# A change to a kernel

A Trainium2 kernel in raw Bass. Each change is traced through the code before it is run; then its result is given, and at the end why.

## The inputs

The reference program's inputs, by name, type and shape:

~~~text
L0_attn_a_hidden_states: float32 [2, 2048, 256]
L0_attn_a_Wq: float32 [256, 256]
L0_attn_a_Wk: float32 [256, 256]
L0_attn_a_Wv: float32 [256, 256]
L0_attn_a_Wc: float32 [256, 256]
L0_attn_a_terrace_mix: float32 [64]
L0_attn_a_index_decays: float32 [16, 64]
L0_attn_a_mega_decays: float32 [16]
L0_attn_b_w_gate: float32 [256, 4]
L0_attn_b_w_q: float32 [256, 128]
L0_attn_b_w_k: float32 [4, 256, 128]
L0_attn_b_w_v: float32 [4, 256, 256]
L0_attn_b_w_gk1: float32 [4, 256, 16]
L0_attn_b_w_gk2: float32 [4, 16, 128]
L0_attn_b_b_gk: float32 [4, 128]
L0_attn_b_w_ks: float32 [256, 128]
L0_attn_b_w_vs: float32 [256, 256]
L0_attn_b_w_gk1s: float32 [256, 16]
L0_attn_b_w_gk2s: float32 [16, 128]
L0_attn_b_b_gks: float32 [128]
L0_attn_b_w_g: float32 [256, 256]
L0_attn_b_w_o: float32 [256, 256]
L0_attn_b_norm_w: float32 [64]
L0_ffn_gate_w: float32 [16, 256]
L0_ffn_w_gate: float32 [16, 256, 128]
L0_ffn_w_up: float32 [16, 256, 128]
L0_ffn_w_down: float32 [16, 128, 256]
L0_ffn_ws_gate: float32 [256, 128]
L0_ffn_ws_up: float32 [256, 128]
L0_ffn_ws_down: float32 [128, 256]
~~~

## The kernel

This version passes the check below. Parts that the changes do not touch are left out, as marked.

~~~python
import numpy as np
import concourse.bass as bass
from concourse import mybir
from contextlib import ExitStack
F32 = mybir.dt.float32
BF16 = mybir.dt.bfloat16
U32 = mybir.dt.uint32
ALU = mybir.AluOpType
ACT = mybir.ActivationFunctionType
AX = mybir.AxisListType
ds = bass.ds
P = 128
B, L, D = 2, 2048, 256
T = B * L
KC = D // P
NT = L // P
LN_EPS = 1e-5
H, DH, SEG = 16, 16, 64
R = L // SEG
HH = H // 2
# ... lines 21 to 27 stand in the diff
SLOTS = 6
class Mem:
    def __init__(self, nc, ctx, tag):
        self.nc, self.ctx, self.tag = nc, ctx, tag
        self.sems = []
        ctx.callback(self.clear)
    def sb(self, name, shape, dt=F32):
        return self.ctx.enter_context(self.nc.sbuf_tensor(self.tag + name, shape, dt))
    def ps(self, name, shape, dt=F32):
        return self.ctx.enter_context(self.nc.psum_tensor(self.tag + name, shape, dt))
    def sem(self, name):
        self.sems.append(self.nc.alloc_semaphore(self.tag + name))
        return self.sems[-1]
    def clear(self):
        self.nc.clear_and_free_semaphores(self.sems)
        self.nc.all_engine_barrier()
def wait_here(eng, sem, value, passed):
    eng.wait_ge(sem, value)
    eng.sem_inc(passed, 1)
def rows(dram, at, tiles):
    return dram[ds(at, tiles * P), :].rearrange("(t p) n -> p t n", p=P)
def make_identity(pool, ident, made):
    pool.memset(ident[:, :], 0.0).then_inc(made, 1)
    pool.wait_ge(made, 1)
    pool.affine_select(out=ident[:, :], in_=ident[:, :], compare_op=ALU.not_equal, fill=1.0, base=0,
                       pattern=[[-1, P]], channel_multiplier=1).then_inc(made, 1)
def phase_project(nc, x, wq, wk, wv, q_parts, k_parts, q_full, k_tok, v_tok):
    with ExitStack() as ctx:
        m = Mem(nc, ctx, "pj_")
        G = 4
        W = G * P
        NS = T // W
        NSB = L // W
        ORDER = (2, 3, 0, 1)
        ident = m.sb("ident", [P, P])
        wqk_s = m.sb("wqk", [P, 2, KC, D])
        wv_s = m.sb("wv", [P, KC, D])
        x_s = m.sb("x", [P, NS, G, D])
        stats, mv = m.sb("stats", [P, NS, G, 6]), m.sb("mv", [P, NS, G, 2])
        std, rstd, nbias = m.sb("std", [P, NS, G]), m.sb("rstd", [P, NS, G]), m.sb("nbias", [P, NS, G])
        eps = m.sb("eps", [P, 1])
        hn = m.sb("hn", [P, G, D])
        hT = m.sb("hT", [P, 2, KC, W])
        full = m.sb("full", [P, 2, 4, W])
        part = m.sb("part", [P, 2, 4, 3, W], BF16)
        rest = m.sb("rest", [P, 2, 4, W])
        kk, vv = m.sb("kk", [P, B, H, NT * DH]), m.sb("vv", [P, B, H, NT * EV])
        p_T = [m.ps(f"T{k}", [P, W]) for k in range(KC)]
        p_qk = [m.ps(f"qk{j}", [P, W]) for j in range(3)]
        p_v = m.ps("v", [P, 2, D])
        p_k = [m.ps(f"k{j}", [P, 2, D]) for j in range(2)]
        w_in, made, ones_set = m.sem("w_in"), m.sem("made"), m.sem("ones_set")
        x_in = [m.sem(f"x_in{n}") for n in range(NS)]
        s_stat, s_var, s_std, s_rstd, s_nb, s_hn = (m.sem(k) for k in ("stat", "var", "std", "rstd", "nbias", "hn"))
        s_T, s_hT, s_qk, s_full = (m.sem(k) for k in ("T", "hT", "qk", "full"))
        s_v, s_vv, s_kT, s_kk = (m.sem(k) for k in ("v", "vv", "kT", "kk"))
        s_c0, s_r, s_c1, s_p2 = (m.sem(k) for k in ("cast0", "rest", "cast1", "part2"))
        g_r, g_p2 = m.sem("pool_rest"), m.sem("pool_part2")
        stored = [m.sem(f"stored{u}") for u in range(2)]
        tok_out = m.sem("tok_out")
        block = ctx.enter_context(nc.Block())
        @block.sync
        def _(sp):
            for n in range(NS):
                sp.dma_start(x_s[:, n, :, :], x[n * W:(n + 1) * W, :].rearrange("(t p) d -> p t d", p=P)
                             ).then_inc(x_in[n], 16)
                if n == 0:
                    sp.dma_start(wqk_s[:, 1, :, :], wk).then_inc(w_in, 16)
                    sp.dma_start(wqk_s[:, 0, :, :], wq).then_inc(w_in, 16)
                    sp.dma_start(wv_s[:, :, :], wv).then_inc(w_in, 16)
            for n in range(NS):
                b, st, u = n // NSB, n % NSB, n % 2
                for i, j in enumerate(ORDER):
                    dst, half = (q_parts, k_parts)[j // 2], j % 2 * P
                    if j < 2:
                        sp.wait_ge(s_full, 4 * n + i + 1)
                        sp.dma_start(q_full[half:half + P, n * W:(n + 1) * W], full[:, u, j, :]).then_inc(stored[u], 16)
                        sp.wait_ge(g_p2, 2 * n + j + 1)
                        sp.wait_ge(s_c1, 4 * n + i + 1)
                    else:
                        sp.wait_ge(s_p2, 2 * n + j - 1)
                    sp.dma_start(dst[:, b * D + half:b * D + half + P, st * W:(st + 1) * W].rearrange("s p t -> p s t"),
                                 part[:, u, j, :, :]).then_inc(stored[u], 16)
                if st % 2:
                    t0, t1 = (st - 1) * G, (st + 1) * G
                    sp.wait_ge(s_vv, 2 * n + 2)
                    sp.wait_ge(s_kk, 2 * n + 2)
                    sp.dma_start(v_tok[b * H:(b + 1) * H, :, t0 * EV:t1 * EV].rearrange("h p n -> p h n"),
                                 vv[:, b, :, t0 * EV:t1 * EV]).then_inc(tok_out, 16)
                    sp.dma_start(k_tok[b * H:(b + 1) * H, :, t0 * DH:t1 * DH].rearrange("h p n -> p h n"),
                                 kk[:, b, :, t0 * DH:t1 * DH]).then_inc(tok_out, 16)
            sp.wait_ge(tok_out, NS * 16)
            for u in range(2):
                sp.wait_ge(stored[u], NS // 2 * 6 * 16)
        @block.gpsimd
        def _(pool):
            pool.memset(eps[:, :], LN_EPS).then_inc(made, 1)
            pool.memset(ident[:, :], 0.0).then_inc(made, 1)
# ... lines 126 to 133 stand in the diff
                    pool.wait_ge(s_c0, 4 * n + j + 3)
                    pool.tensor_tensor(rest[:, u, j, :], full[:, u, j, :], part[:, u, j, 0, :], ALU.subtract).then_inc(g_r, 1)
                for j in range(2):
                    pool.wait_ge(s_c1, 4 * n + j + 3)
                    pool.tensor_tensor(part[:, u, j, 2, :], rest[:, u, j, :], part[:, u, j, 1, :], ALU.subtract).then_inc(g_p2, 1)
        @block.vector
        def _(dve):
            def stats_of(n):
                dve.wait_ge(x_in[n], 16)
                for t in range(G):
                    nc.vector.bn_stats(stats[:, n, t, :], x_s[:, n, t, :]).then_inc(s_stat, 1)
                dve.wait_ge(s_stat, (n + 1) * G)
                for t in range(G):
                    nc.vector.bn_aggr(mv[:, n, t, :], stats[:, n, t, :]).then_inc(s_var, 1)
            def scale_of(n):
                dve.wait_ge(s_std, n + 1)
                nc.vector.reciprocal(rstd[:, n, :], std[:, n, :]).then_inc(s_rstd, 1)
                dve.wait_ge(s_rstd, n + 1)
                nc.vector.scalar_tensor_tensor(nbias[:, n, :], mv[:, n, :, 0], -1.0, rstd[:, n, :], ALU.mult,
                                               ALU.mult).then_inc(s_nb, 1)
            stats_of(0)
            scale_of(0)
            stats_of(1)
            scale_of(1)
            for n in range(NS):
                u = n % 2
                if n >= 2:
                    dve.wait_ge(stored[u], n // 2 * 6 * 16)
                for i, j in ((0, 2), (1, 3)):
                    dve.wait_ge(s_full, 4 * n + i + 1)
                    nc.vector.tensor_copy(part[:, u, j, 0, :], full[:, u, j, :]).then_inc(s_c0, 1)
                for i, j in ((0, 2), (1, 3)):
                    dve.wait_ge(s_c0, 4 * n + i + 1)
                    nc.vector.tensor_tensor(rest[:, u, j, :], full[:, u, j, :], part[:, u, j, 0, :], ALU.subtract
                                            ).then_inc(s_r, 1)
                for i, j in ((0, 2), (1, 3)):
                    dve.wait_ge(s_r, 2 * n + i + 1)
                    nc.vector.tensor_copy(part[:, u, j, 1, :], rest[:, u, j, :]).then_inc(s_c1, 1)
                for i, j in ((2, 0), (3, 1)):
                    dve.wait_ge(s_full, 4 * n + i + 1)
                    nc.vector.tensor_copy(part[:, u, j, 0, :], full[:, u, j, :]).then_inc(s_c0, 1)
                for i, j in ((0, 2), (1, 3)):
                    dve.wait_ge(s_c1, 4 * n + i + 1)
                    nc.vector.tensor_tensor(part[:, u, j, 2, :], rest[:, u, j, :], part[:, u, j, 1, :], ALU.subtract
                                            ).then_inc(s_p2, 1)
                if n + 2 < NS:
                    stats_of(n + 2)
                for i, j in ((2, 0), (3, 1)):
                    dve.wait_ge(g_r, 2 * n + j + 1)
                    nc.vector.tensor_copy(part[:, u, j, 1, :], rest[:, u, j, :]).then_inc(s_c1, 1)
                if n + 2 < NS:
                    scale_of(n + 2)
        @block.scalar
        def _(act):
            act.wait_ge(made, 1)
            def deviation(n):
                act.wait_ge(s_var, (n + 1) * G)
                nc.scalar.activation(std[:, n, :], mv[:, n, :, 1], ACT.Sqrt, bias=eps[:, 0:1]).then_inc(s_std, 1)
            def normalise(n):
                act.wait_ge(s_nb, n + 1)
                if n:
                    act.wait_ge(s_T, n * KC)
                for t in range(G):
                    ins = nc.scalar.activation(hn[:, t, :], x_s[:, n, t, :], ACT.Identity, bias=nbias[:, n, t:t + 1],
                                               scale=rstd[:, n, t:t + 1])
                ins.then_inc(s_hn, 1)
            def keep_turned(n):
                for k in range(KC):
                    act.wait_ge(s_T, n * KC + k + 1)
                    if n >= 2 and k == 0:
                        act.wait_ge(s_v, 2 * (n - 2) + 2)
                    nc.scalar.copy(hT[:, n % 2, k, :], p_T[k][:, :]).then_inc(s_hT, 1)
            def keep_full(n, i):
                j = ORDER[i]
                act.wait_ge(s_qk, 4 * n + i + 1)
                if n >= 2 and i == 0:
                    act.wait_ge(stored[n % 2], n // 2 * 6 * 16)
                    act.wait_ge(s_kT, 2 * (n - 2) + 2)
                nc.scalar.activation(full[:, n % 2, j, :], p_qk[(4 * n + i) % 3][:, :], ACT.Copy,
                                     scale=-SCALE if j < 2 else 1.0).then_inc(s_full, 1)
            def keep_v(n, i):
# ... lines 215 to 221 stand in the diff
                b, t0 = n // NSB, n % NSB * G + 2 * i
                act.wait_ge(s_kT, 2 * n + i + 1)
                nc.scalar.copy(kk[:, b, :, :].rearrange("p h (t e) -> p t h e", e=DH)[:, t0:t0 + 2, :, :],
                               p_k[i][:, :, :].rearrange("p t (h e) -> p t h e", h=H)).then_inc(s_kk, 1)
            deviation(0)
            normalise(0)
            deviation(1)
            keep_turned(0)
            for n in range(NS):
                keep_full(n, 0)
                keep_full(n, 1)
                if n + 1 < NS:
                    normalise(n + 1)
                keep_full(n, 2)
                keep_full(n, 3)
                keep_v(n, 0)
                if n + 1 < NS:
                    keep_turned(n + 1)
                if n + 2 < NS:
                    deviation(n + 2)
                keep_v(n, 1)
                keep_k(n, 0)
                keep_k(n, 1)
        @block.tensor
        def _(pe):
            pe.wait_ge(made, 3)
            def turn(n):
                pe.wait_ge(s_hn, n + 1)
                if n:
                    pe.wait_ge(s_hT, n * KC)
                for k in range(KC):
                    for t in range(G):
                        ins = nc.tensor.transpose(p_T[k][:, t * P:(t + 1) * P], hn[:, t, k * P:(k + 1) * P], ident[:, :])
                    ins.then_inc(s_T, 1)
            def dims(n, i):
                j, v = ORDER[i], 4 * n + i
                if v >= 3:
                    pe.wait_ge(s_full, v - 2)
                for k in range(KC):
                    ins = nc.tensor.matmul(p_qk[v % 3][:, :], wqk_s[:, j // 2, k, j % 2 * P:(j % 2 + 1) * P],
                                           hT[:, n % 2, k, :], start=(k == 0), stop=(k == KC - 1))
                ins.then_inc(s_qk, 1)
            def values(n, i):
                if n or i:
                    pe.wait_ge(s_vv, 2 * n + i)
                for t in range(2):
                    at = (2 * i + t) * P
                    for k in range(KC):
                        ins = nc.tensor.matmul(p_v[:, t, :], hT[:, n % 2, k, at:at + P], wv_s[:, k, :], start=(k == 0),
                                               stop=(k == KC - 1))
                ins.then_inc(s_v, 1)
            def turn_keys(n, i):
                pe.wait_ge(s_full, 4 * n + 2)
# ... lines 275 to 295 left out
NQ = 4
KK = 3
QUADS = [(i, 7 - i, 8 + i, NT - 1 - i) for i in range(NQ)]
MISSING = 3.0e38
def phase_attend(nc, q_parts, k_parts, k_tok, v_tok, terrace_mix, index_decays, mega_decays, Y, kv_dram, x, q_full, wc, kvc,
                 q0, x0, wc_s):
    with ExitStack() as ctx:
        m = Mem(nc, ctx, "at_")
        TW = SEG + P
        KVW = DH * DH + 1
# ... lines 306 to 315 left out
        def unit(g, k):
            return g // NQ * UH + first[g % NQ] + k
        def unit_end(g):
            return unit(g, 0) + 1 + len(units[g % NQ])
# ... lines 320 to 322 left out
        mask32 = m.sb("mask32", [P, TW])
        mask = m.sb("mask", [P, 2, 2 * TW], BF16)
# ... lines 325 to 329 left out
        sq, sk = m.sb("sq", [SLOTS * DH, 2, L], BF16), m.sb("sk", [SLOTS * DH, 2, L], BF16)
        kh = m.sb("kh", [P, 2, NT * DH])
        vh, vs = m.sb("vh", [P, 2, NT * EV]), m.sb("vs", [P, 2, NT * EV])
        kvo = m.sb("kvo", [P, NT, KVW])
        E = m.sb("E", [P, P * NT * (NT - 1) // 2 + 4 * P])
        Tt = m.sb("Tt", [P, NQ, NQ, TW])
        TTs = m.sb("TTs", [P, 2, NQ * P])
        mn, rs = m.sb("mn", [P, NQ, NQ, KK]), m.sb("rs", [P, NQ, NQ, KK])
# ... lines 338 to 344 left out
        kvr, kvn = m.sb("kvr", [P, KVW]), m.sb("kvn", [R, 2, DH * DH])
        den, rden = m.sb("den", [R, 1]), m.sb("rden", [R, 1])
        S = [m.ps(f"S{j}", [P, CH]) for j in range(NS_B)]
# ... lines 348 to 354 left out
        s_S, s_mn, s_E = m.sem("S_written"), m.sem("minima"), m.sem("E_done")
        s_top, s_diff, s_f = m.sem("top"), m.sem("diff"), m.sem("f")
        s_ds, s_w, s_c2 = m.sem("diag_sums"), m.sem("weights"), m.sem("c2")
# ... lines 358 to 365 left out
        def _(sp):
            for u in range(2):
                sp.dma_start(tmix[u * SEG:(u + 1) * SEG, :], terrace_mix).then_inc(cin, 16)
                sp.dma_start(dec[u * SEG:(u + 1) * SEG, :], index_decays).then_inc(cin, 16)
            sp.dma_start(lam_raw[:, :], mega_decays.to_broadcast([R, H])).then_inc(cin, 16)
            def load_qk(n):
                u, slot = n % 2, 0
                for lo, hi in Q_PARTS:
                    for part in range(lo, hi):
                        sp.dma_start(sq[slot * DH:(slot + 1) * DH, u, :],
                                     q_parts[part, n * DH:(n + 1) * DH, :]).then_inc(qk_in[u], 16)
                        slot += 1
                slot = 0
                for part, reps in enumerate(K_REPS):
                    for _ in range(reps):
                        sp.dma_start(sk[slot * DH:(slot + 1) * DH, u, :],
                                     k_parts[part, n * DH:(n + 1) * DH, :]).then_inc(qk_in[u], 16)
                        slot += 1
            def load_kv(n):
# ... lines 385 to 387 left out
                sp.dma_start(vs[0:SEG, u, EV:NT * EV], v_tok[n, SEG:P, 0:(NT - 1) * EV]).then_inc(kv_in[u], 16)
                sp.dma_start(vs[SEG:P, u, :], v_tok[n, 0:SEG, :]).then_inc(kv_in[u], 16)
# ... lines 390 to 395 left out
            for n in range(NHEAD):
                if n + 2 < NHEAD:
                    sp.wait_ge(s_S, (n + 1) * UH)
                    load_qk(n + 2)
                    sp.wait_ge(s_O, (n + 1) * NQ)
                    sp.wait_ge(s_kvo, n + 1)
                    load_kv(n + 2)
                sp.wait_ge(s_kvn, n + 1)
                sp.dma_start(kv_dram[n, :, :, :].rearrange("d r e -> r d e"),
                             kvn[:, n % 2, :].rearrange("r (d e) -> r d e", d=DH)).then_inc(kv_out[n % 2], 16)
                if n == H + 1:
                    for u in range(2):
                        sp.wait_ge(kv_out[u], 16 * (n // 2 + 1))
                    sp.dma_start(kvc[:, :, :, :], kv_dram[0:H, :, :, :].rearrange("(j h) d r e -> (h d) j r e", j=KC)
                                 ).then_inc(ahead, 16)
                    sp.dma_start(q0[:, :, :], q_full[:, 0:4 * P].rearrange("(k p) t -> p k t", k=KC)).then_inc(ahead, 16)
                    sp.dma_start(x0[:, :, :], rows(x, 0, 4)).then_inc(ahead, 16)
                    sp.dma_start(wc_s[:, :, :], wc).then_inc(ahead, 16)
            sp.wait_ge(ahead, 64)
            for u in range(2):
                sp.wait_ge(kv_out[u], 16 * (NHEAD // 2))
        @block.gpsimd
        def _(pool):
            make_identity(pool, ident, made)
            pool.memset(mask32[:, :], 0.0).then_inc(made, 1)
            pool.wait_ge(made, 3)
            pool.affine_select(out=mask32[:, :], in_=mask32[:, :], compare_op=ALU.is_ge, fill=MASKED, base=SEG,
                               pattern=[[-1, TW]], channel_multiplier=1).then_inc(made, 1)
            pool.wait_ge(made, 4)
            pool.memset(mask32[SEG:P, 0:SEG], MASKED).then_inc(made, 1)
            pool.wait_ge(made, 5)
            pool.memset(eid[:, :, :], 0.0).then_inc(made, 1)
            pool.wait_ge(made, 6)
            pool.iota(gap_i[:, :], pattern=[[1, R]], base=-1, channel_multiplier=-1).then_inc(made, 1)
            pool.wait_ge(made, 7)
            pool.tensor_copy(identb[:, :], ident[:, :]).then_inc(made, 1)
            for z in range(2):
                ins = pool.tensor_copy(mask[:, z, :].rearrange("p (s c) -> p s c", s=2),
                                       mask32[:, :].unsqueeze(1).to_broadcast([P, 2, TW]))
            ins.then_inc(made, 1)
            pool.wait_ge(made, 9)
            pool.memset(mask[:, 1, 0:SEG], MASKED).then_inc(made, 1)
            pool.memset(mn[:, :, :, :], MISSING)
            pool.memset(rs[:, :, :, :], 0.0)
            pool.memset(kvo[:, :, DH * DH:KVW], 1.0)
            pool.memset(c2[:, :, :, :, :], 0.0).then_inc(s_ready, 1)
            pool.wait_ge(s_ready, 1)
            pool.memset(vs[0:SEG, :, 0:EV], 0.0).then_inc(s_ready, 1)
            pool.wait_ge(s_ready, 2)
            pool.wait_ge(cdone, 3 + H)
            pool.affine_select(out=decay[0:R, :, :], in_=decay[0:R, :, :], compare_op=ALU.is_gt, fill=0.0, base=0,
                               pattern=[[0, H], [1, R]], channel_multiplier=-1).then_inc(made, 1)
            def differences(g):
                pool.wait_ge(s_top, g + 1)
                pool.tensor_tensor(diff[:, g % 2, :, :], mn[:, g % NQ, :, :],
                                   top[:, g % 2, :].unsqueeze(2).to_broadcast([P, NQ, KK]), ALU.subtract
                                   ).then_inc(s_diff, 1)
# ... lines 453 to 459 stand in the diff
                pool.wait_ge(s_w, 3 * g + 2)
                pool.tensor_tensor(tot[:, g % 2, :], tot2[:, :], fr[:, :, 2], ALU.add).then_inc(s_tot, 1)
                pool.wait_ge(s_inv, g + 1)
                pool.tensor_tensor(fi[:, :, :], f[:, q, :, :], inv[:, g % 2, :].unsqueeze(2).to_broadcast([P, NQ, KK]),
                                   ALU.mult).then_inc(s_w, 1)
                pool.wait_ge(s_w, 3 * g + 3)
                if g >= 2:
                    pool.wait_ge(s_P, g - 1)
                h = g // NQ % H
                pool.tensor_tensor(c2[:, g % 2, :, :, PAD:PAD + 2],
                                   fi[:, :, :].unsqueeze(3).to_broadcast([P, NQ, KK, 2]),
                                   eid[:, h, :].unsqueeze(1).unsqueeze(1).to_broadcast([P, NQ, KK, 2]),
                                   ALU.mult).then_inc(s_c2, 1)
            def products(n, t0, t1):
                u = n % 2
                if t0 == 0:
                    pool.wait_ge(kv_in[u], (n // 2 + 1) * KV_LOADS)
                    if n:
                        pool.wait_ge(s_KV, n)
                k3 = kh[:, u, :].rearrange("p (t d) -> p t d", t=NT)
                v3 = vh[:, u, :].rearrange("p (t e) -> p t e", t=NT)
                for t in range(t0, t1):
                    ins = pool.tensor_tensor(kvo[:, t, 0:DH * DH].rearrange("p (d e) -> p d e", d=DH),
                                             k3[:, t, :].unsqueeze(2).to_broadcast([P, DH, DH]),
                                             v3[:, t, 0:DH].unsqueeze(1).to_broadcast([P, DH, DH]), ALU.mult)
                if t1 == NT:
                    ins.then_inc(s_kvo, 1)
# ... lines 487 to 499 stand in the diff
        @block.scalar
        def _(act):
            act.wait_ge(cin, 80)
            act.wait_ge(made, 7)
            nc.scalar.activation(tw[:, :], tmix[:, :], ACT.Sigmoid).then_inc(cdone, 1)
            for u in range(2):
                nc.scalar.activation(eid[u * SEG:(u + 1) * SEG, :, u], dec[u * SEG:(u + 1) * SEG, :],
                                     ACT.Exp).then_inc(cdone, 1)
            act.wait_ge(s_lam, 2)
            for h in range(H):
                nc.scalar.activation(decay[0:R, h, :], gap[:, :], ACT.Exp, scale=lam[:, h:h + 1]).then_inc(cdone, 1)
            act.wait_ge(s_ready, 2)
            def window_exps(g):
                q = g % NQ
                v = unit(g, 0)
                if g >= NQ:
                    act.wait_ge(s_P, g - NQ + 1)
                act.wait_ge(s_mn, v + 1)
                for s in range(NQ):
                    at = s // 2 * CW + s % 2 * TW
                    ins = nc.scalar.activation(Tt[:, q, s, :], S[v % NS_B][:, at:at + TW], ACT.Exp,
                                               bias=mn[:, q, s, 0:1], scale=-1.0)
                ins.then_inc(s_E, 1)
            def exps(g, k):
                q = g % NQ
                v = unit(g, k)
                s, j, c0, w = units[q][k - 1]
                at = e_at[QUADS[q][s]] + c0
                act.wait_ge(s_mn, v + 1)
                nc.scalar.activation(E[:, at:at + w], S[v % NS_B][:, 0:w], ACT.Exp, bias=mn[:, q, s, 1 + j:2 + j],
                                     scale=-1.0, accum_out=rs[:, q, s, 1 + j:2 + j]).then_inc(s_E, 1)
            def factors(g):
                act.wait_ge(s_diff, g + 1)
                nc.scalar.activation(f[:, g % NQ, :, :], diff[:, g % 2, :, :], ACT.Exp, scale=-1.0).then_inc(s_f, 1)
            def keep_pcs(n):
                act.wait_ge(s_P, (n + 1) * NQ)
                if n:
                    act.wait_ge(s_pT, n)
                nc.scalar.copy(pcs_s[:, :], pcs[:, :]).then_inc(s_pc, 1)
            def keep_pcsT(n):
                act.wait_ge(s_pT, n + 1)
                if n:
                    act.wait_ge(s_KV, n)
                nc.scalar.copy(pcsT[:, :], M[:, :]).then_inc(s_pTs, 1)
            def keep_kvr(n):
                act.wait_ge(s_KV, n + 1)
                if n:
                    act.wait_ge(s_K2, n)
                nc.scalar.copy(kvr[:, :], M[:, 0:KVW]).then_inc(s_kvr, 1)
            window_exps(0)
            for k in range(1, 1 + len(units[0])):
                exps(0, k)
            for g in range(NG):
                n, q = divmod(g, NQ)
                if g + 1 < NG:
                    window_exps(g + 1)
                    last = len(units[(g + 1) % NQ])
                    for k in range(1, 1 + last):
                        exps(g + 1, k)
                        if k == 1:
                            factors(g)
                        if n and k == 4 and q == 0:
                            keep_pcs(n - 1)
                        if n and k == 5 and q == 1:
                            keep_pcsT(n - 1)
                        if n and k == 5 and q == 2:
                            keep_kvr(n - 1)
            factors(NG - 1)
            keep_pcs(NHEAD - 1)
            keep_pcsT(NHEAD - 1)
            keep_kvr(NHEAD - 1)
        @block.vector
        def _(dve):
            dve.wait_ge(cin, 80)
            dve.wait_ge(made, 7)
            nc.vector.tensor_scalar(lam[:, :], lam_raw[:, :], float(SEG), float(np.log(2.0)), ALU.mult,
                                    ALU.min).then_inc(s_lam, 1)
            nc.vector.tensor_scalar(gap[:, :], gap_i[:, :], 0.0, None, ALU.max).then_inc(s_lam, 1)
            dve.wait_ge(cdone, 1)
            dve.wait_ge(s_ready, 2)
            def window_minima(g):
                v = unit(g, 0)
                dve.wait_ge(s_S, v + 1)
                nc.vector.tensor_reduce(
                    mn[:, g % NQ, :, 0].rearrange("p (b s) -> p b s", b=2),
                    S[v % NS_B][:, :].rearrange("p (b c) -> p b c", b=2)[:, :, 0:2 * TW].rearrange(
                        "p b (s c) -> p b s c", s=2), AX.X, ALU.min).then_inc(s_mn, 1)
            def minima(g, k):
                q = g % NQ
                v = unit(g, k)
# ... lines 590 to 598 stand in the diff
                nc.vector.tensor_reduce(top[:, g % 2, :], mn[:, q, :, :], AX.X, ALU.min).then_inc(s_top, 1)
            def inverses(g):
                dve.wait_ge(s_tot, g + 1)
                nc.vector.reciprocal(inv[:, g % 2, :], tot[:, g % 2, :]).then_inc(s_inv, 1)
            def keep_transposed(g):
                dve.wait_ge(s_TT, 2 * g + 2)
                if g >= 2:
                    dve.wait_ge(s_O, g - 1)
                nc.vector.tensor_copy(TTs[:, g % 2, :], M[:, :]).then_inc(s_TTs, 1)
            def outputs(g):
                n, q = divmod(g, NQ)
# ... lines 610 to 615 stand in the diff
                    ins = nc.vector.scalar_tensor_tensor(
                        Y[:, b * NT + c * 8 + q:b * NT + c * 8 + 8 - q:7 - 2 * q, h * DH:(h + 1) * DH], o[:, 2 * c:2 * c + 2, 0:DH], tw[:, 0:1],
                        inv_t[:, g % 2, 2 * c:2 * c + 2].unsqueeze(2).to_broadcast([P, 2, DH]), ALU.mult, ALU.mult)
                ins.then_inc(s_Y, 1)
            def normalise(n):
                u = n % 2
                dve.wait_ge(s_K2, n + 1)
                nc.vector.tensor_scalar(den[:, :], M[0:R, DH * DH:KVW], NOISE_EPS, None, ALU.add).then_inc(s_den, 1)
                dve.wait_ge(s_den, 2 * n + 1)
                nc.vector.reciprocal(rden[:, :], den[:, :]).then_inc(s_den, 1)
                dve.wait_ge(s_den, 2 * n + 2)
                if n >= 2:
                    dve.wait_ge(kv_out[u], n // 2 * 16)
                nc.vector.tensor_scalar(kvn[:, u, :], M[0:R, 0:DH * DH], rden[:, 0:1], None, ALU.mult).then_inc(s_kvn, 1)
            window_minima(0)
# ... lines 631 to 643 stand in the diff
                window_minima(g + 1)
                for k in range(1, 1 + len(units[(g + 1) % NQ])):
                    minima(g + 1, k)
# ... lines 647 to 658 stand in the diff
            pe.wait_ge(made, 10)
            def window(g):
                n, q = divmod(g, NQ)
                u, v = n % 2, unit(g, 0)
                if q == 0:
                    pe.wait_ge(qk_in[u], (n // 2 + 1) * QK_LOADS)
                if v >= NS_B:
                    pe.wait_ge(s_E, v - NS_B + 1)
                for b in range(2):
                    nc.tensor.matmul(S[v % NS_B][:, b * CW:b * CW + 2 * TW], identb[:, :],
                                     mask[:, 1 if q == 0 and b == 0 else 0, :], start=True, stop=True)
                    for s in range(2 * b, 2 * b + 2):
                        t = QUADS[q][s]
                        lo = 0 if t else SEG
                        at = b * CW + s % 2 * TW
                        ins = nc.tensor.matmul(S[v % NS_B][:, at + lo:at + TW], sq[:, u, t * P:(t + 1) * P],
                                               sk[:, u, t * P - SEG + lo:(t + 1) * P], start=False, stop=True,
                                               skip_group_check=True)
                ins.then_inc(s_S, 1)
            def scores(g, k):
                n, q = divmod(g, NQ)
                u, v = n % 2, unit(g, k)
                s, j, c0, w = units[q][k - 1]
                t = QUADS[q][s]
                if v >= NS_B:
                    pe.wait_ge(s_E, v - NS_B + 1)
                for c in range(0, w, CW):
                    cw = min(CW, w - c)
                    ins = nc.tensor.matmul(S[v % NS_B][:, c:c + cw], sq[:, u, t * P:(t + 1) * P],
                                           sk[:, u, c0 + c:c0 + c + cw], start=True, stop=True)
                ins.then_inc(s_S, 1)
            def transposes(g, e):
                q = g % NQ
                if e == 0:
                    pe.wait_ge(s_E, unit(g, 0) + 1)
                    if g:
                        pe.wait_ge(s_Y, g)
                    if g >= NQ and q == 2:
                        pe.wait_ge(s_pTs, g // NQ)
                    if g >= NQ and q == 3:
                        pe.wait_ge(s_kvr, g // NQ)
                    if g >= 2 * NQ and q == 0:
                        pe.wait_ge(s_kvn, g // NQ - 1)
                else:
                    pe.wait_ge(s_TT, 2 * g + 1)
                half = slice(e * SEG, (e + 1) * SEG)
                for s in range(NQ):
                    ins = nc.tensor.transpose(M[:, s * P + e * SEG:s * P + (e + 1) * SEG],
                                              Tt[half, q, s, e * SEG:e * SEG + P], ident[half, half])
                ins.then_inc(s_TT, 1)
            def values(g):
                n, q = divmod(g, NQ)
                u = n % 2
                if q == 0:
                    pe.wait_ge(kv_in[u], (n // 2 + 1) * KV_LOADS)
                pe.wait_ge(s_TTs, g + 1)
                for s, t in enumerate(QUADS[q]):
                    for e, v in enumerate((vs, vh)):
                        ins = nc.tensor.matmul(M[e * SEG:(e + 1) * SEG, s * EV:(s + 1) * EV],
                                               TTs[:, g % 2, s * P + e * SEG:s * P + (e + 1) * SEG],
                                               v[:, u, t * EV:(t + 1) * EV], start=True, stop=True)
# ... lines 720 to 726 left out
            def sums(g, s, parts):
# ... lines 728 to 734 left out
                if 0 in parts:
                    ins = add_to(t % 4, (t // 4 * P, t // 4 * P + P), c2[:, g % 2, s, 0, PAD - 2 * t:PAD - 2 * t + R],
                                 Tt[:, q, s, SEG:TW].unsqueeze(1), n)
# ... lines 738 to 810 left out
def phase_merge(nc, x, q_full, Y, kvc, q0, x0, wc_s, kv_dram, terrace_mix, hx, K):
    with ExitStack() as ctx:
# ... lines 813 to 816 left out
        SS = W // SEG
# ... lines 818 to 820 left out
        own = m.sb("own", [P, HH, DH])
        kvc1 = m.sb("kvc1", [P, KC, R, DH])
        qs, x_s = m.sb("qT", [P, KC, T - LW]), m.sb("x", [P, (T - LW) // P, D])
        state = m.sb("state", [P, 2, KC, SS, HH, DH])
# ... lines 825 to 837 left out
        def queries(n, k, t, s):
            at = n * W + t * P + s * SEG
            return q0[:, k, at:at + SEG] if at < LW else qs[:, k, at - LW:at - LW + SEG]
# ... lines 841 to 843 left out
        def _(sp):
            for u in range(2):
                sp.dma_start(tmix[u * SEG:(u + 1) * SEG, :], terrace_mix).then_inc(cin, 16)
# ... lines 847 to 855 left out
        def _(pool):
            pool.memset(own[:, :, :], 1.0).then_inc(made, 1)
            pool.wait_ge(made, 1)
            pool.affine_select(out=own[:, :, :], in_=own[:, :, :], compare_op=ALU.is_ge, fill=0.0, base=0,
                               pattern=[[-DH, HH], [0, DH]], channel_multiplier=1).then_inc(made, 1)
            pool.wait_ge(made, 2)
            pool.affine_select(out=own[:, :, :], in_=own[:, :, :], compare_op=ALU.is_ge, fill=0.0, base=DH - 1,
                               pattern=[[DH, HH], [0, DH]], channel_multiplier=-1).then_inc(made, 1)
# ... lines 864 to 879 left out
            for n in range(NS):
                b, r0 = n * W // L, n * W % L // SEG
# ... lines 882 to 886 left out
                for j in range(KC):
                    pool.tensor_tensor(out=state[:, n % 2, j, :, :, :],
                                       in0=src[:, j, r0:r0 + SS, :].unsqueeze(2).to_broadcast([P, SS, HH, DH]),
                                       in1=own[:, :, :].unsqueeze(1).to_broadcast([P, SS, HH, DH]), op=ALU.mult
# ... lines 891 to 945 left out
        def _(pe):
            def outputs(n):
                if n >= 2 and n % 2 == 0:
                    pe.wait_ge(q_in[n // 2], 16)
                pe.wait_ge(s_state, KC * (n + 1))
                if n >= 2:
                    pe.wait_ge(s_y, n - 1)
                for t in range(G):
                    for j in range(KC):
                        for s in range(2):
                            ins = nc.tensor.matmul(lin[n % 2][s * SEG:(s + 1) * SEG, t * D + j * P:t * D + (j + 1) * P],
                                                   queries(n, j, t, s),
                                                   state[:, n % 2, j, 2 * t + s, :, :].rearrange("p h e -> p (h e)"),
                                                   start=True, stop=True)
                ins.then_inc(s_lin, 1)
# ... lines 961 to 980 left out
            outputs(0)
            outputs(1)
            turn(0)
            for n in range(NS):
                if n + 2 < NS:
                    outputs(n + 2)
# ... lines 987 to 998 left out
def phase_moe(nc, acc, tw, gate, w_gu, w_down, xs, yb, memory_rows, x_out, tag, hx, K):
    with ExitStack() as ctx:
# ... lines 1001 to 1038 left out
        before, step_at = m.sb("before", [P, NE]), m.sb("step_at", [P, NE])
# ... lines 1040 to 1213 left out
        def _(dve):
# ... lines 1215 to 1236 left out
            for n in range(NS):
# ... lines 1238 to 1270 left out
                nc.vector.tensor_reduce(here[:, :], sel[:, :, :].rearrange("p g e -> p e g"), AX.X, ALU.add
# ... lines 1272 to 1282 left out
                nc.vector.tensor_reduce(slot_f[:, :, :], mine[:, :, :, :], AX.X, ALU.add).then_inc(s_chain, 1)
# ... lines 1284 to 1305 left out
            nc.vector.tensor_reduce(pe_j[:, :], before[:, :], AX.X, ALU.add).then_inc(s_spread, 1)
            nc.vector.tensor_tensor(step_at[:, :], step_at[:, :], before[:, :], ALU.mult).then_inc(s_spread, 1)
            dve.wait_ge(s_spread, 3)
            nc.vector.tensor_reduce(row_j[:, :], step_at[:, :], AX.X, ALU.add).then_inc(s_spread, 1)
# ... lines 1310 to 1484 left out
def phase_route(nc, acc, tw_f, yb, w_gate, gx, hT_dram, tw_dram, weights, w_gk1t, w_gk2, w12):
    with ExitStack() as ctx:
# ... lines 1487 to 1533 left out
        def _(sp):
# ... lines 1535 to 1548 left out
            for n in range(NS):
# ... lines 1550 to 1555 left out
                if n == 2:
                    sp.dma_start(w1t[:, :, :], w_gk1t).then_inc(low_in, 16)
                    sp.dma_start(w2[:, :, :], w_gk2).then_inc(low_in, 16)
                    for to, src in weights:
# ... lines 1560 to 1565 left out
            sp.wait_ge(weights_in, len(weights) * 16)
# ... lines 1567 to 1641 left out
        def _(dve):
# ... lines 1643 to 1666 left out
            for n in range(NS):
# ... lines 1668 to 1671 left out
                nc.vector.tensor_reduce(mx[:, :], logit, AX.X, ALU.max).then_inc(s_chain, 1)
# ... lines 1673 to 1678 left out
                nc.vector.tensor_reduce(esum[:, :], ex[:, :, :], AX.X, ALU.add).then_inc(s_chain, 1)
# ... lines 1680 to 1707 left out
                if n != NS // B - 1:
                    nc.vector.tensor_reduce(here[:, :], sel[:, :, :].rearrange("p g e -> p e g"), AX.X, ALU.add
# ... lines 1710 to 1726 left out
                nc.vector.tensor_reduce(slot_f[:, :, :], mine[:, :, :, :], AX.X, ALU.add).then_inc(s_tw, 1)
# ... lines 1728 to 1788 left out
def phase_gla(nc, gx, hT_dram, wq, wk, wv, w12, bg, yb, o_dram, ident, later, won, wo, nw):
    with ExitStack() as ctx:
        m = Mem(nc, ctx, "gl_")
        U = 4
        UP = U * P
# ... lines 1794 to 1799 left out
        BASE, TOP = 0, len(BLOCKS) + 1
# ... lines 1801 to 1816 left out
        X, Y = m.sb("X", [P, 2, TOP + 1, UP]), m.sb("Y", [P, 2, TOP + 1, UP])
# ... lines 1818 to 1827 left out
        S = m.ps("S", [P, GH, 512])
# ... lines 1829 to 1988 left out
        def _(act):
# ... lines 1990 to 2028 left out
            def carry(a, levels):
                z = a % 2
                for i in levels:
# ... lines 2032 to 2039 left out
                    x0 = X[:, z, l, :].rearrange("p (n r) -> p n r", r=2 * s)
                    x1 = X[:, z, l + 1, :].rearrange("p (n r) -> p n r", r=2 * s)
# ... lines 2042 to 2110 left out
        def _(dve):
# ... lines 2112 to 2140 left out
            def base(a):
# ... lines 2142 to 2146 left out
                nc.vector.scalar_tensor_tensor(X[:, z, 1, :], GB[0][:, :], QSCALE, eP[:, :], ALU.mult, ALU.mult
                                               ).then_inc(s_base, 1)
                dve.wait_ge(s_ex, 4 * a + 3)
                nc.vector.scalar_tensor_tensor(X[:, z, 0, :], GB[0][:, :], QSCALE, eD[:, :], ALU.mult, ALU.mult
# ... lines 2151 to 2155 left out
            def carry(a, levels):
                z = a % 2
                for i in levels:
# ... lines 2159 to 2171 left out
                    x0 = X[:, z, l, :].rearrange("p (n r) -> p n r", r=2 * s)
                    x1 = X[:, z, l + 1, :].rearrange("p (n r) -> p n r", r=2 * s)
# ... lines 2174 to 2237 left out
        def _(pe):
# ... lines 2239 to 2305 left out
            def at(i, l, u, h, lo, hi):
                return X[h * GK:(h + 1) * GK, i % 2, l, u * P + lo:u * P + hi]
# ... lines 2308 to 2343 left out
            def output(i, p):
# ... lines 2345 to 2355 left out
                for v in range(2):
                    u = 2 * p + v
                    nc.tensor.matmul(O[:, v * D:(v + 1) * D], X[:, i % 2, TOP, u * P:(u + 1) * P],
# ... lines 2359 to 2613 left out
def build(nc, a, ctx):
# ... lines 2615 to 2618 left out
    k_tok, v_tok = scratch("k_tok", [B * H, P, NT * DH]), scratch("v_tok", [B * H, P, NT * EV])
    kv_dram = scratch("kv_sums", [B * H, DH, R, DH])
    phase_project(nc, a["x"], a["a_wq"], a["a_wk"], a["a_wv"], q_parts, k_parts, q_full, k_tok, v_tok)
    whole = ctx.enter_context
    Y = whole(nc.sbuf_tensor("stream", [P, B * NT, D], F32))
    tw = whole(nc.sbuf_tensor("stream_tw", [P, NTT, TOPK], F32))
    with ExitStack() as shared:
        kvc = shared.enter_context(nc.sbuf_tensor("am_kvc", [P, KC, R, DH], F32))
# ... lines 2627 to 2637 left out
    with ExitStack() as shared:
# ... lines 2639 to 2643 left out
        with ExitStack() as kept:
# ... lines 2645 to 2648 left out
            weights = ((wq[:, :, :], a["b_wq"]), (wk[:, :, :, :], a["b_wk"]), (wv[:, :, :, :], a["b_wv"]),
                       (bg[:, :], a["b_bias"]))
            phase_route(nc, Y, tw, yb, a["b_gate"], gx, hT_dram, tw_dram, weights, a["b_gk1t"], a["b_gk2"], w12)
# ... lines 2652 to 2659 left out
def kernel(**inputs):
# ... lines 2661 to 2669 left out
    arrays = {
# ... lines 2671 to 2675 left out
        "a_mix": a["terrace_mix"].reshape(SEG, 1),
# ... lines 2677 to 2704 left out
~~~

## The check

Each version is built for the chip and then run in the instruction-level simulator with its race detector on. The run must end, and the outputs must be finite and agree with the reference within bounds. A version can fail by a data race, a semaphore race, a deadlock, NaN or inf, wrong values, a read of memory that it has not written, or a refusal by the build. The simulator fills memory that was never written with NaN and refuses most reads of bytes that still belong to an earlier tile. The race detector takes semaphore waits and drains, with what follows from them, as order. Queue order serves between TensorE's matmuls and transposes, except in the row-tile case below; on another engine it does not order a compute instruction's write after an earlier compute instruction's read, whatever the distance. It also counts as data races, when nothing orders them, two engines on one PSUM bank and 32-partition quadrant, reads included; two matmuls from different row tiles of one tiling mode into one bank and quadrant; and two Pool instructions in which different Q7 cores both read or both write the same 16 partitions, the cores being counted from each operand's start partition. A wait on an engine's compute instruction covers its earlier compute instructions. Most reads of SBUF or PSUM bytes last written under another tensor's name are refused, padding included.

## Change 1, to the kernel above

~~~diff
--- before.py
+++ after.py
@@ -21,7 +21,7 @@
 NOISE_EPS = 1e-5
 MASKED = 1.0e30
 CW = 512
-EV = DH + 1
+EV = DH + 2
 SCALE = float(DH) ** -0.5
 Q_PARTS = ((0, 3), (0, 2), (0, 1))
 K_REPS = (3, 2, 1)
@@ -126,8 +126,11 @@
             pool.wait_ge(made, 2)
             pool.affine_select(out=ident[:, :], in_=ident[:, :], compare_op=ALU.not_equal, fill=1.0, base=0,
                                pattern=[[-1, P]], channel_multiplier=1).then_inc(made, 1)
-            pool.memset(vv[:, :, :, :].rearrange("p b h (t e) -> p (b h) t e", e=EV)[:, :, :, DH:EV], 1.0
-                        ).then_inc(ones_set, 1)
+            v4 = vv[:, :, :, :].rearrange("p b h (t e) -> p (b h) t e", e=EV)
+            pool.memset(v4[:, :, :, DH:EV], 1.0).then_inc(ones_set, 1)
+            pool.wait_ge(ones_set, 1)
+            pool.memset(v4[SEG:P, :, :, DH + 1:EV], 0.0).then_inc(ones_set, 1)
+            pool.wait_ge(ones_set, 2)
             for n in range(NS):
                 u = n % 2
                 for j in range(2):
@@ -215,7 +218,7 @@
                 b, t0 = n // NSB, n % NSB * G + 2 * i
                 act.wait_ge(s_v, 2 * n + i + 1)
                 if n == 0 and i == 0:
-                    act.wait_ge(ones_set, 1)
+                    act.wait_ge(ones_set, 2)
                 nc.scalar.copy(vv[:, b, :, :].rearrange("p h (t e) -> p t h e", e=EV)[:, t0:t0 + 2, :, 0:DH],
                                p_v[:, :, :].rearrange("p t (h e) -> p t h e", h=H)).then_inc(s_vv, 1)
             def keep_k(n, i):
@@ -453,7 +456,7 @@
             def weights(g):
                 q = g % NQ
                 pool.wait_ge(s_f, g + 1)
-                pool.wait_ge(s_ds, g + 1)
+                pool.wait_ge(s_ds, 2 * g + 2)
                 pool.tensor_tensor(fr[:, :, :], f[:, q, :, :], rs[:, q, :, :], ALU.mult).then_inc(s_w, 1)
                 pool.wait_ge(s_w, 3 * g + 1)
                 pool.tensor_tensor(tot2[:, :], fr[:, :, 0], fr[:, :, 1], ALU.add).then_inc(s_w, 1)
@@ -487,13 +490,13 @@
             differences(0)
             for g in range(NG):
                 n, q = divmod(g, NQ)
-                weights(g)
                 if q == 3:
                     products(n, 0, 5)
                 elif n and q == 0:
                     products(n - 1, 5, 10)
                 elif n and q == 1:
                     products(n - 1, 10, NT)
+                weights(g)
                 if g + 1 < NG:
                     differences(g + 1)
             products(NHEAD - 1, 5, NT)
@@ -590,9 +593,6 @@
                 s, j, c0, w = units[q][k - 1]
                 dve.wait_ge(s_S, v + 1)
                 nc.vector.tensor_reduce(mn[:, q, s, 1 + j:2 + j], S[v % NS_B][:, 0:w], AX.X, ALU.min).then_inc(s_mn, 1)
-            def diag_sums(g):
-                dve.wait_ge(s_E, unit(g, 0) + 1)
-                nc.vector.tensor_reduce(rs[:, g % NQ, :, 0], Tt[:, g % NQ, :, SEG:TW], AX.X, ALU.add).then_inc(s_ds, 1)
             def tops(g):
                 q = g % NQ
                 dve.wait_ge(s_mn, unit_end(g))
@@ -610,6 +610,8 @@
                 b, h = divmod(n, H)
                 o = M[:, 0:NQ * EV].rearrange("p (s e) -> p s e", s=NQ)
                 dve.wait_ge(s_O, g + 1)
+                nc.vector.tensor_copy(rs[0:SEG, q, :, 0], o[0:SEG, :, DH + 1]).then_inc(s_ds, 1)
+                nc.vector.tensor_copy(rs[SEG:P, q, :, 0], o[SEG:P, :, DH]).then_inc(s_ds, 1)
                 nc.vector.reciprocal(inv_t[:, g % 2, :], o[:, :, DH]).then_inc(s_invt, 1)
                 dve.wait_ge(s_invt, g + 1)
                 for c in range(2):
@@ -631,13 +633,12 @@
             for k in range(1, 1 + len(units[0])):
                 minima(0, k)
             tops(0)
-            diag_sums(0)
             for g in range(NG):
                 n, q = divmod(g, NQ)
                 if g + 1 == NG:
-                    inverses(g)
                     keep_transposed(g)
                     outputs(g)
+                    inverses(g)
                     if n:
                         normalise(n - 1)
                     break
@@ -647,12 +648,12 @@
                     if k == 2:
                         keep_transposed(g)
                     if k == 3:
+                        outputs(g)
+                    if k == 4:
                         inverses(g)
-                        outputs(g)
                 tops(g + 1)
                 if n and q == 3:
                     normalise(n - 1)
-                diag_sums(g + 1)
             normalise(NHEAD - 1)
         @block.tensor
         def _(pe):
~~~

### Trace

1. The diff in order.
 - `EV` goes from 17 to 18. It sets the shapes of `vv`, `v_tok`, `vh`, `vs` and the matmul columns in `M`.
 - The Pool setup of `vv` gets a second memset, with `ones_set` reaching 2.
 - `keep_v` waits `ones_set` 2.
 - `weights` waits `s_ds` 2g+2.
 - Pool issues `products` before `weights`.
 - `diag_sums` (a DVE reduce of `Tt` into `rs[..., 0]`) is removed.
 - `outputs` gets two copies from `M` to `rs[:, q, :, 0]`, each incrementing `s_ds`.
 - `inverses(g)` moves after `outputs(g)`, to k == 4 and in the tail.

2. `EV` = 18, space. In the project phase, in bytes per partition: ident 512, wqk 4096, wv 2048, x 32768, stats to eps 1412, hn 4096, hT 8192, full 16384, part 24576, rest 16384, kk 32768, vv 32·16·18·4 = 36864. The sum is 180100, far below about 212992. In the attend phase `vh` and `vs` grow by 128 bytes each. That total cannot be formed, and the growth is small. `M` holds 4·18 = 72 output columns of 512.

3. Who writes every byte of `vv`? `keep_v` writes 0:DH of each 18-wide group and the first memset writes 16:18 on all partitions. The second sets column 17 to 0 on partitions 64 to 127. The store of tiles t0 to t1 waits `s_vv`, and ACT passed `ones_set` 2 before its first `s_vv`, so Pool's writes precede the DMA.

4. Do different Q7 cores write the same partitions unordered? `v4[SEG:P, ...]` starts at 64, so core counting differs from the full memset. `pool.wait_ge(ones_set, 1)` stands before it and `pool.wait_ge(ones_set, 2)` after it. The first wait also covers the earlier `ident` and `eps` instructions. The Trainium skill's GPSIMD page asks for such a completion wait where a Pool instruction reads partitions that a different core wrote. The patterns are partition, 32, 16, 2 for the first memset and partition, 32, 16, 1 for the second: legal and small. Closed.

5. Do the new columns compute the old sum? The old value is the sum of `Tt[:, SEG:TW]`, keys 0 to 127 of the tile.
 - Rows 64 to 127 (e = 1) multiply `Tt[64:128, 64:192]` with `vh`, whose column DH is 1 on all tokens. That is the sum over keys 0 to 127, the same.
 - Rows 0 to 63 (e = 0) multiply columns 0:128, keys −64 to 63, with `vs`. `vs[SEG:P]` comes from tokens 0:64, column 17 = 1. `vs[0:SEG]` comes from tokens 64:128 of the previous tile, column 17 = 0. That sums keys 0 to 63. Keys 64 to 127 are causally masked in `mask32` (base 64, column ≤ row + 64), so their exponentials are 0.
 - For t = 0, `vs[0:SEG, :, 0:EV]` is memset to 0 with the new width.
 
 `o[0:SEG, :, DH + 1]` and `o[SEG:P, :, DH]` match this. The inverse still uses column DH, where `vs` has 1 on both halves, so the window total is unchanged.

6. Are the copies legal? Each is fp32, [64, 4] from PSUM to SBUF, with one tensor input, starting at partition 0 or 64. Both read after `dve.wait_ge(s_O, g + 1)`, which covers `values(g)`. Does PE overwrite `M` under them? `transposes(g+1)` waits `s_Y` g+1, whose increment comes later on DVE than the copies, so the wait covers them. Other PE writers of `M` stand in omitted lines, untouched. The copies lie inside the interval from `s_O` to `s_Y` in which the reciprocal already read the same `M`.

7. `rs` hazards.
 - `weights(g)` reads `rs[:, q]` after `s_ds` 2g+2. Increments run 2 per g (g = 0: 2; g = 5: 12; last: 2·NG), all by DVE in order, and Pool waits only for the even totals. The part sums `rs[..., 1+j]` are covered by `s_f` g+1, since ACT issues `factors(g)` after all `exps(g, k)`.
 - Is the overwrite at g+4 ordered after Pool's read for g? DVE waited `s_tot` g+1 in `inverses(g)`, whose increment follows `fr` on Pool. Closed by `dve.wait_ge(s_tot, g + 1)`.
 - The initial memset precedes `s_ready` 2, which DVE waits.

8. Waits that left with `diag_sums`: DVE's `s_E` unit(g, 0)+1. Did the overwrite of `mn` need it? `window_minima(g)` waits `s_S` v+1. For that slot PE waited `s_E` v−NS_B+1. `S` is 2·CW wide, two banks, so NS_B is at most 4. All units of g−4 are older than that, so ACT's bias reads are ordered. Pool's read of `mn` in `differences(g-4)` is ordered through `s_f`, `s_tot` and `inverses(g-4)`. `Tt` loses a reader, and its overwrite still waits `s_P`.

9. Does k == 4 exist for every group? Were a group short, `inverses` would be skipped and Pool would hang. Quad 0 has t = 0, 7, 8, 15. With width at most 1024 that gives at least 1 + 1 + 2 = 4 units. For the other quads t = 9, 10, 11 and 14, 13, 12 take two each, with two small ones, so 6. So k == 4 is reached; the builder of `units` is omitted, but KK = 3 and CH = 1024 fix this.

10. Deadlock through the new chain: `outputs(g)` → `s_ds` → `weights(g)` → `s_tot` → `inverses(g)` → `s_inv` → `c2`. On DVE `outputs(g)` precedes `inverses(g)` in both loop and tail. Could PE do `sums(g)` before `values(g)`? That order is in omitted lines. `keep_pcs(n-1)` waits `s_P` 4n at g = 4n, k = 4, which suggests that sums run one group late, when `values` of the group is already past. The earlier DVE order would have allowed the bad order, so a residual doubt stays.

11. Pool order. At g = 4n+3 `products(n, 0, 5)` waits `s_KV` n before `weights(4n+3)`. `keep_kvr(n-1)` needs that same `s_KV` in ACT's iteration 4n+2, and `transposes(4n+3)` waits `s_kvr` n. So the KV matmul precedes `outputs(4n+3)` and needs nothing from `weights(4n+3)`. It does need `s_kvo` n, from Pool at 4n+1. At q = 0 and 1 `products` has no wait. No cycle appears.

12. Later handoffs. `differences(g+1)` now starts after `outputs(g)`. ACT's `factors(g+1)` comes after `exps(g+2, 1)`, whose minima follow DVE's iteration g, so nothing waits backwards. `top[(g+1)%2]` is rewritten after `inverses(g)`, beyond `differences(g-1)`. `inv[g%2]` is rewritten after `s_tot` g+1, which follows the multiply of g−2 on Pool. `inv_t[g%2]` is reused after `s_O` g+1, which follows PE's wait on `s_Y`.

13. Weighing. No fault was found. The riskiest new access is the copy into `rs[:, q, :, 0]`, closed by `s_ds` 2g+2 for the reader and `s_tot` for the overwrite. What remains is the unseen order of `sums` and `values` on PE, a possible deadlock. The forecast is a pass.

Verdict before the run: it passes the check (chance of passing: 85 in 100).

### Result

The version passed the check. It also gave the right result on a Trainium2 chip.

## Why change 1 passed

A near version failed with a data race:

~~~text
RaceCondition: Serialization hazard (Pool instruction with Q7 core 0 writing SBUF partitions 64-79 then Pool instruction with Q7 core 4 writing SBUF partitions 64-79): the earlier instruction is Pool instruction #10 and engine Pool is only synchronized with Pool instructions through #9 when the current instruction issues; two Q7 cores both reading, or both writing, the same 16 SBUF partitions at the same time can corrupt data and hang the Pool engine (seen on trn2 hardware). Make the Pool engine wait for the earlier instruction's completion before it issues the current one.
Earlier instruction:
[cut]
~~~

From that version to this one:

~~~diff
--- before.py
+++ after.py
@@ -131,4 +131,5 @@
             pool.wait_ge(ones_set, 1)
             pool.memset(v4[SEG:P, :, :, DH + 1:EV], 0.0).then_inc(ones_set, 1)
+            pool.wait_ge(ones_set, 2)
             for n in range(NS):
                 u = n % 2
~~~

The place where this could most easily break is the added `pool.memset(v4[SEG:P, :, :, DH + 1:EV], 0.0)`. Its operand starts at partition 64, so Q7 core 0 writes partitions 64-79. The next Pool compute instruction is `pool.tensor_tensor(rest[:, u, j, :], ...)`, which starts at partition 0, so core 4 writes partitions 64-79. The rule comes from the message and the check: two cores must not both write the same 16 partitions unless Pool waits for the earlier instruction's completion.

`pool.wait_ge(ones_set, 2)` is that wait. The near version lacks only this line, and its message names core 0 and then core 4 on partitions 64-79. The pair is likely the second memset and the first `rest` subtraction. The message prints #10, but the instruction text is cut.

The wait on `s_c0` could not replace it. For n = 0, j = 0 it asks for 3, which rests on `keep_full(0, 2)`, and ACT issues that before `keep_v(0, 0)` waits for `ones_set` 2. On the other side, `pool.wait_ge(ones_set, 1)` orders the full-width memset before the half-width one.

The values hold as well: column `DH + 1` is 0 for tokens 64-127, so rows 0-63 sum keys 0-63 only, and the mask zeroes their later keys.

The trace in hindsight. The forecast was right. Step 4 decided it: it asked whether different Q7 cores write the same partitions and closed that with the waits for 1 and 2, though it did not name the `rest` subtraction that the second wait protects. The byte sum of 180100, the `s_ds` counts (2 at g = 0, 12 at g = 5) and the key ranges recount correctly.

Step 9 rested on a guess: "CH = 1024" and the builder of `units` are not printed. Step 10 rested on left-out lines for the order of `sums` and `values` on PE. The pass settles both doubts for this build: every group reached `inverses`, and no cycle arose. Step 8's bound on `NS_B` also leans on the omitted `CH`.

To carry over. When a Pool instruction starting at a partition such as 64 is added among ones starting at 0, count the Q7 cores from each operand's start. Check for a wait on completion both before it and before the next Pool instruction that touches those partitions, and do not count on another engine's semaphore unless it follows that completion.
